# A change to a kernel

A Trainium2 kernel in raw Bass. Each change is traced through the code before it is run; then its result is given, and at the end why.

## The inputs

From the reference program:

~~~python
kernel_name = 'mk_adaln_d1_jaxref_r4_bd4b18'
~~~

The reference program's inputs, by name, type and shape:

~~~text
L0_attn_x: float32 [8, 1024, 256]
L0_attn_A: float32 [256, 256]
L0_attn_B: float32 [256, 256]
L0_attn_C: float32 [256, 256]
L0_attn_gamma: float32 [256]
L0_attn_beta: float32 [256]
L0_ffn_wf: float32 [256, 256]
L0_ffn_uf: float32 [256, 256]
L0_ffn_bf: float32 [256]
L0_ffn_wi: float32 [256, 256]
L0_ffn_ui: float32 [256, 256]
L0_ffn_bi: float32 [256]
L0_ffn_wc: float32 [256, 256]
L0_ffn_uc: float32 [256, 256]
L0_ffn_bc: float32 [256]
L0_ffn_wo: float32 [256, 256]
L0_ffn_uo: float32 [256, 256]
L0_ffn_bo: float32 [256]
L0_ffn_in_c: float32 [256]
L0_c: float32 [8, 256]
L0_wmod: float32 [256, 1536]
~~~

## The kernel

This version passes the check below. Parts that the changes do not touch are left out, as marked.

~~~python
import concourse.bass as bass
from concourse import mybir
from contextlib import ExitStack
class At:
    def __init__(self, i, c):
        self.i, self.c = i, c
    def lin(self, k, c0=0):
        c = k * self.c + c0
        return c if isinstance(self.i, int) else self.i * (2 * k) + c
    def half(self, k, back, c0=0):
        c = k * ((self.c - back) // 2) + c0
        return c if isinstance(self.i, int) else self.i * k + c
def adaln_kernel(nc, x, A, B, C, gamma, beta, wf, uf, bf, wi, ui, bi, wc, uc, bc, wo, uo, bo, in_c, cond, wmod, out):
# ... lines 14 to 19 left out
    P = 128
    NB, S, D = x.shape
    K = P // NB
    L = S // K
    H = D // P
    SKIP = 16
    PAIRS = L // 2
    SP0 = SKIP // 2
    RP1 = PAIRS - SP0
    W = 2 * D
# ... lines 30 to 34 left out
    LATE = ["wf", "wi", "wc", "uf", "ui", "uc", "wo", "uo"]
    FIRST = ["cond", "ca", "x0", "sa", "B", "x1", "x2", "wm1", "A", "x3", "wm2", "x4", "C", "x5"]
    LOADS = {3: ["bias"], 4: ["x6"], 5: ["x7", "wf"], 6: ["wi"], 7: ["wc"], 8: ["uf"], 9: ["ui"], 10: ["uc"],
             11: ["wo"], 12: ["uo"], 13: ["tabs"]}
    RAW = 12
    THREE = 8
    TB = 16
    NT = L // TB
    HT = TB // 2
    POS = TB * K
# ... lines 45 to 47 left out
    NU = NT * NB
    U0 = UNITS1 - RP1 - R1LAG
    LATE1 = {32: (0, 1), 33: (2, 3), 34: (4, 5), 35: (6, 7)}
    CSEQ = [(0, 0, 0, 7), (0, 0, 2, 7), (0, 1, 0, 8), (0, 0, 4, 8), (0, 0, 6, 8), (0, 1, 2, 9), (0, 1, 4, 10), (0, 1, 6, 11)]
    CSEQ += [(T, j, 2 * q, 8 * T + 4 + 4 * j + q) for T in range(1, NT) for j in range(2) for q in range(4)]
# ... lines 53 to 62 stand in the diff
    wmod_v = wmod.rearrange("(k p) n -> p k n", p=P)
    h_park = nc.dram_tensor("h_park", [L, P, D], f32, kind="Internal").ap()
    h_park_t = h_park.rearrange("t (b k) d -> b t k d", b=NB)
    rows_d = nc.dram_tensor("rows_d", [NB, 4, D], f32, kind="Internal").ap()
    ctx = ExitStack()
    with ctx:
        def sb(name, shape, dt=f32):
            return ctx.enter_context(nc.sbuf_tensor(name, shape, dt))
        def sem(name):
            return ctx.enter_context(nc.semaphore(name))
        ident = sb("ident", [P, P])
# ... lines 74 to 76 left out
        AT = sb("AT", [P, H, D])
        uoT = sb("uoT", [P, H, D])
        SPLIT = ["C", "wf", "wi", "wc", "uf", "ui", "uc", "wo"]
        whi = {n: sb(n + "T_hi", [P, H, D], f32r) for n in SPLIT}
        wlo = {n: sb(n + "T_lo", [P, H, D], f32r) for n in SPLIT}
# ... lines 82 to 91 left out
        state = sb("state", [P, PAIRS * W])
        hsh = sb("hsh", [P, 2, H, NB, HT, K], f32r)
        hsl = sb("hsl", [P, 2, H, NB, HT, K], f32r)
        hs = sb("hs", [P, H, NB, 4, K])
        hi = sb("hi", [P, 2, H, POS], f32r)
        lo = sb("lo", [P, 2, H, POS], f32r)
        wx = sb("wx", [P, NWX, W])
        xin = sb("xin", [P, 2, W])
# ... lines 100 to 104 left out
        cst = sb("cst", [P, H, POS])
        chi = sb("chi", [P, H, POS], f32r)
        clo = sb("clo", [P, H, POS], f32r)
        uvec = sb("uvec", [P, W])
        tA = sb("tA", [P, 2, W])
        tW = sb("tW", [P, 2, D])
# ... lines 111 to 128 left out
        again = sb("again", [1, 1], i32)
# ... lines 130 to 158 left out
        psR, psC, psT, psF, psI, psG, psW, psO = (bank(n) for n in (
            "psR", "psC", "psT", "psF", "psI", "psG", "psW", "psO"))
        BANK = {"B": psI, "A": psG, "C": psI}
# ... lines 162 to 215 left out
        s_tW = [sem(f"s_tW{i}") for i in range(2)]
        s_tG = [sem(f"s_tG{i}") for i in range(2)]
        s_h = [sem(f"s_hin{i}") for i in range(3)]
        s_r = sem("s_r")
        s_pre = sem("s_pre")
# ... lines 221 to 224 left out
        s_C = sem("s_C")
        s_z = sem("s_z")
# ... lines 227 to 245 left out
        s_lo = sem("s_lo")
# ... lines 247 to 249 left out
        s_g = sem("s_g")
# ... lines 251 to 255 left out
        s_U = sem("s_U")
        s_u = sem("s_u")
        s_W = sem("s_W")
        s_wx = sem("s_wx")
        s_ua = sem("s_ua")
        s_ot = sem("s_ot")
        s_ob = sem("s_ob")
# ... lines 263 to 268 stand in the diff
        s_oz = sem("s_oz")
        s_fin = sem("s_fin")
        s_out = sem("s_out")
        k_diff = sem("k_diff")
        k_sum = sem("k_sum")
        k_flag = sem("k_flag")
        s_apart = sem("s_apart")
        of_start = [*q_w.values(), *q_wm.values(), q_cond, q_bias, q_wT, q_whi, q_wlo, q_lT, q_lhi, q_llo, q_sig,
                    q_silu, q_scTp, q_scT, q_mod, q_tab, q_col, q_colt, q_rowT, q_cb, q_rows, q_sbc, q_wob, q_wobr, q_wobd, q_gb, q_shr, q_shc, q_bias0,
                    *a_x, *a_xp, a_stats, a_mv, a_ve, a_rstd, a_tmp, a_h, *a_park, *a_park3, a_T, a_hT,
                    a_hl, a_sc, a_B, a_xb, a_r, a_pre, a_tanh, a_end]
# ... lines 280 to 286 stand in the diff
            return list(zip(cuts, cuts[1:] + [end]))
        RUNS1 = ranges([*range(max(LOADS) + 2), *range(RP1, UNITS1)], UNITS1)
        def walk(eng, runs, unit):
# ... lines 290 to 305 left out
        def row(p, off=0, n=W):
            return state[:, bass.ds(p * W + off, n)]
        def xb_of(t, m):
            return state[:, (t // 2) * W + m * D + (t % 2) * P:(t // 2) * W + m * D + (t % 2 + 1) * P]
# ... lines 310 to 315 left out
        def tiles_of(n):
            b = n % NB
            return state[:, (n // NB) * HT * W:(n // NB + 1) * HT * W].rearrange("p (j b d) -> p j b d", j=2, b=NB)[:, :, b, :]
        def two(t):
            return t.rearrange("p (j d) -> p j d", j=2)
        def both(t):
            return t.rearrange("p (o d) -> p o d", o=1).broadcast_to([P, 2, D])
        def projected(T, j, b=None):
            return 1 + max(c for c, (t, i, first, _) in enumerate(CSEQ) if (t, i) == (T, j) and b in (None, first))
        def gb_of(o):
            i = o - LAST
            if i < 0:
# ... lines 328 to 338 stand in the diff
            eng.sem_inc(s_apart, 1)
        def rounds(eng, body, name):
            left = eng.alloc_register("rounds_" + name)
            eng.reg_mov(left, K)
            with eng.Fori(0, left) as r:
                body()
                eng.wait_ge(k_flag, 1)
                eng.reg_mov(left, eng.value_load(again[0:1, 0:1], min_val=0, max_val=K))
# ... lines 347 to 350 left out
        def _(sp):
            weights = dict(zip(("A", "B", "C", "wf", "wi", "wc", "uf", "ui", "uc", "wo", "uo"),
                               (A, B, C, wf, wi, wc, uf, ui, uc, wo, uo)))
            def load(what):
                if what == "cond":
                    sp.dma_start(cn, cond).then_inc(q_cond, 16)
                elif what == "ca":
                    sp.dma_start(wm[0][:, :, D:W], wmod_v[:, :, D:W]).then_inc(q_wm["ca"], 16)
                elif what == "sa":
                    sp.dma_start(wm[0][:, :, 0:D], wmod_v[:, :, 0:D]).then_inc(q_wm["sa"], 16)
                elif what in ("wm1", "wm2"):
                    j = int(what[2])
                    sp.dma_start(wm[j], wmod_v[:, :, j * W:(j + 1) * W]).then_inc(q_wm[what], 16)
                elif what[0] == "x":
# ... lines 365 to 368 left out
                    sp.dma_start(tile1(i), x_v[:, (SP0 + i) * W:(SP0 + i + 1) * W]).then_inc(done, 16)
                elif what == "bias":
                    for dst, src in ((bias[:, 0, :], bf), (bias[:, 1, :], bi), (bias[:, 2, :], bc), (c0[:, :], in_c)):
                        sp.dma_start(dst, src.rearrange("(m p) -> p m", p=P),
                                     allow_slow_non_contiguous=True).then_inc(q_bias, 16)
                    for dst, src in ((gamma_b, gamma), (beta_b, beta), (bo_b, bo)):
                        sp.dma_start(dst, src.rearrange("(o n) -> o n", o=1).broadcast_to([NB, D])).then_inc(q_bias, 16)
# ... lines 376 to 395 left out
            def steps(n, j):
                first = (n // NB) * TB + j * HT
                return slice(first, first + HT)
            def load_h(c):
                T, j, b, _ = CSEQ[c]
                if c >= 3:
                    sp.wait_ge(s_z, c - 2)
                for i in range(2):
                    sp.dma_start(hin[:, c % 3, i * D:(i + 1) * D],
                                 h_park_t[b + i, T * TB + j * HT:T * TB + (j + 1) * HT, :, :]).then_inc(s_h[c % 3], 16)
            def load_x(m):
                if m >= 2:
                    sp.wait_ge(s_x1, m - 1)
                for j in range(2):
                    sp.dma_start(xin[:, m % 2, j * D:(j + 1) * D],
                                 x_t[m % NB, steps(m, j), :, :]).then_inc(s_x[m % 2], 16)
                sp.dma_start(tA[:, m % 2, :],
                             rows_d[m % NB:m % NB + 1, 0:2, :].rearrange("o i d -> o (i d)").broadcast_to([P, W])
                             ).then_inc(s_tA[m % 2], 16)
            def load_w(n):
                if n == 0:
                    sp.wait_ge(q_wobd, 16)
                if n >= 2:
                    sp.wait_ge(s_wx, n - 1)
                sp.dma_start(tW[:, n % 2, :], rows_d[n % NB:n % NB + 1, 3, :].broadcast_to([P, D])).then_inc(s_tW[n % 2], 16)
            def load_g(o):
                if o >= 2:
                    sp.wait_ge(s_ob, o - 1)
                sp.dma_start(tG[:, o % 2, :], rows_d[o % NB:o % NB + 1, 2, :].broadcast_to([P, D])).then_inc(s_tG[o % 2], 16)
            def load_last():
                sp.wait_ge(s_z, len(CSEQ))
                sp.wait_ge(s_x1, NU)
                for i in range(3):
                    sp.dma_start(two(hin[:, i, :]), rows_d[2 * i:2 * i + 2, 2, :].rearrange("(o b) d -> o b d", o=1)
                                 .broadcast_to([P, 2, D])).then_inc(s_tL, 16)
                sp.dma_start(two(xin[:, 0, :]), rows_d[6:8, 2, :].rearrange("(o b) d -> o b d", o=1)
                             .broadcast_to([P, 2, D])).then_inc(s_tL, 16)
# ... lines 433 to 442 stand in the diff
            def unit2(u):
                if u == U0:
                    load_h(0)
# ... lines 446 to 451 left out
                for c, (_, _, _, at) in enumerate(CSEQ):
                    if c >= 5 and at == u + 2:
                        load_h(c)
                if has(u, ML + 1, NU - 2):
# ... lines 456 to 460 left out
                if has(u, XL, NU - 1):
                    load_w(u - XL + 1)
                if has(u, OL - 1, LAST):
                    load_g(u - OL + 1)
                if u == XL + NU - 1:
                    load_last()
                if has(u, OL, LAST):
                    store(u - OL)
                if u == OL:
                    clear(of_start)
            left = sp.alloc_register("rounds_sp")
            sp.reg_mov(left, K)
            with sp.Fori(0, left) as r:
# ... lines 474 to 479 left out
                    sp.wait_ge(a_park[i], 16 * ((PAIRS - THREE) // 2))
                sp.wait_ge(a_T, PAIRS)
                sp.wait_ge(a_tmp, 2 * PAIRS)
# ... lines 483 to 494 stand in the diff
                sp.wait_ge(s_out, 32 * NU)
                clear([s_out])
                sp.sem_inc(r_next, 1)
        @block.gpsimd
        def _(pool):
            pool.memset(ident[:, :], 0.0).then_inc(q_ident, 1)
            pool.wait_ge(q_ident, 1)
            pool.affine_select(out=ident[:, :], in_=ident[:, :], compare_op=ALU.not_equal, fill=1.0, base=0,
# ... lines 503 to 509 left out
            def tables(i):
                given = mods[:, 0:4:3, :]
                if i == 0:
                    pool.wait_ge(q_col, 2)
                    pool.tensor_scalar(signs[:, 0:2, :], given, 0.0, 2.0, ALU.is_ge, ALU.mult).then_inc(q_colt, 1)
                elif i == 1:
                    pool.wait_ge(q_colt, 1)
                    pool.tensor_scalar(signs[:, 0:2, :], signs[:, 0:2, :], -1.0, None, ALU.add).then_inc(q_colt, 1)
                elif i == 2:
                    pool.wait_ge(q_colt, 2)
                    pool.tensor_tensor(sizes[:, 0:2, :], signs[:, 0:2, :], given, ALU.mult).then_inc(q_colt, 1)
                elif i == 3:
                    pool.wait_ge(q_colt, 3)
                    pool.tensor_scalar(sizes[:, 0:2, :], sizes[:, 0:2, :], 0.25, None, ALU.max).then_inc(q_colt, 1)
                elif i == 4:
                    pool.wait_ge(q_colt, 4)
                    pool.tensor_tensor(sizes[:, 0, :], sizes[:, 0, :], signs[:, 0, :], ALU.mult).then_inc(q_colt, 1)
                    pool.tensor_tensor(rows[:, 2, :], sizes[:, 1, :], signs[:, 1, :], ALU.mult).then_inc(q_colt, 1)
                else:
                    pool.wait_ge(q_bias, 16 * 7)
                    pool.wait_ge(q_colt, 6)
                    pool.tensor_tensor(rows[:, i - 5, :], sizes[:, 0, :], (gamma_b, beta_b)[i - 5], ALU.mult).then_inc(q_colt, 1)
# ... lines 532 to 557 left out
            def unit2(u):
# ... lines 559 to 565 left out
                if norm:
                    pool.wait_ge(s_mvA, 2 * m + 2)
                    pool.tensor_tensor(veA[:, :], mvA[:, :, 1], epst[:, :], ALU.add).then_inc(s_veA, 1)
# ... lines 569 to 573 left out
                    pool.tensor_tensor(nmA[:, :], ngA[:, :], rstdA[:, :], ALU.mult).then_inc(s_nA, 1)
                if has(o, 0, LAST):
                    pool.wait_ge(s_ot, o + 1)
                    pool.wait_ge(s_tG[o % 2], 16 * (o // 2 + 1))
                    t = two(wx[:, o % NWX, :])
                    pool.tensor_tensor(t, t, both(gb_of(o)), ALU.mult).then_inc(s_ob, 1)
                if norm:
                    pool.wait_ge(s_zn, 2 * m + 2)
                    pool.tensor_tensor(two(zn[:, :]), two(zn[:, :]), both(tA[:, m % 2, 0:D]), ALU.mult).then_inc(s_zg, 1)
                if has(u, U0, PAIRS - U0) and u != ML:
                    if o >= 0:
                        pool.wait_ge(s_fin, o + 1)
                    elif norm:
                        pool.wait_ge(s_x1, m + 1)
                    low(u)
                if has(o + 1, 0, LAST):
                    if o >= 0:
                        pool.wait_ge(s_fin, o + 1)
                    pool.wait_ge(s_wx, o + 2)
                    pool.wait_ge(s_u, (o + 1) // NB + 1)
                    t = wx[:, (o + 1) % NWX, :]
                    pool.tensor_tensor(t, t, uvec[:, :], ALU.add).then_inc(s_ua, 1)
                if norm:
                    pool.wait_ge(s_mvB, 2 * m + 2)
                    pool.tensor_tensor(veB[:, :], mvB[:, :, 1], epst[:, :], ALU.add).then_inc(s_veB, 1)
                    pool.wait_ge(s_veB, m + 1)
                    pool.wait_ge(s_xn, 2 * m)
                    pool.tensor_tensor(rstdB[:, :], veB[:, :], mhalf[:, :], ALU.pow).then_inc(s_rB, 1)
                    pool.wait_ge(s_rB, m + 1)
                    pool.wait_ge(s_ngB, m + 1)
                    pool.tensor_tensor(nmB[:, :], ngB[:, :], rstdB[:, :], ALU.mult).then_inc(s_nB, 1)
# ... lines 605 to 610 stand in the diff
                    pool.wait_ge(s_ot, LAST + TANHS.index(o) + 1)
# ... lines 612 to 617 stand in the diff
                    unit2(u)
                last_outputs()
            rounds(pool, body, "pool")
        @block.scalar
        def _(act):
# ... lines 623 to 625 left out
            def weight(name):
                act.wait_ge(q_wT, EARLY.index(name) + 1)
                src = BANK[name][:, :].rearrange("p (k d) -> p k d", k=H)
                dst = whi[name] if name in whi else AT
                act.activation(dst[:, :, :], src, ACT.Copy).then_inc(q_whi, 1)
            def late(i):
                act.wait_ge(q_lT, i + 1)
                dst = whi[LATE[i]] if LATE[i] in whi else uoT
                act.activation(dst[:, :, :], LBANK[i % 2][:, :].rearrange("p (k d) -> p k d", k=H), ACT.Copy).then_inc(q_lhi, 1)
# ... lines 635 to 637 left out
            def tanhs(v, tt):
                for m in range(H):
                    act.wait_ge(a_pre, v.lin(4, -4 * R1LAG + 2 * tt + m + 1))
                    act.activation(hs[:, m, :, tt, :], by_chunk(pre[:, m * P:(m + 1) * P]), ACT.Tanh).then_inc(a_tanh, 1)
            def unit1(v, ref):
# ... lines 643 to 667 left out
                if has(ref, 1, PAIRS):
                    act.wait_ge(a_rstd, v.lin(1))
                    for tt in range(2):
                        act.wait_ge(a_tmp, v.lin(2, tt - 1))
                        h = htok(ref - 1)[:, tt * D:(tt + 1) * D]
                        act.activation(h, h, ACT.Copy, scale=rstd[:, tt:tt + 1]).then_inc(a_sc, 1)
                if ref == 3:
                    act.wait_ge(q_mod, 3)
                    act.activation(mods[:, 0:2, :], psF[0:NB, :].rearrange("b (i d) -> b i d", i=2), ACT.Copy).then_inc(q_col, 1)
# ... lines 677 to 680 left out
            def step(t):
                if t >= 4:
                    act.wait_ge(s_hsl, (t - 4) // 2 + 1)
                if t < 2 * XL:
                    for m in range(H):
                        act.wait_ge(s_pre, 2 * t + m + 1)
                        act.activation(hs[:, m, :, t % 4, :], by_chunk(pre[:, m * P:(m + 1) * P]), ACT.Tanh).then_inc(s_tanh, 1)
                else:
                    act.wait_ge(s_pre, 2 * t + 2)
                    act.activation(hs[:, :, :, t % 4, :], by_half(pre[:, :]), ACT.Tanh).then_inc(s_tanh, H)
            def high(p):
                act.wait_ge(s_tanh, 4 * p + 4)
                if p >= 8:
                    act.wait_ge(s_C, projected(p // 8 - 1, p // 4 % 2))
                j, t = p // 4 % 2, p % 4 * 2
                act.activation(pair_of(hsh[:, j], t), pair_of(hs, 2 * p % 4), ACT.Copy).then_inc(s_hsh, 1)
            def normal(dst, m, nm, rstd, done):
                for j in range(2):
                    act.activation(dst[:, j * D:(j + 1) * D], tiles_of(m)[:, j, :], ACT.Identity, bias=nm[:, j:j + 1],
# ... lines 700 to 704 left out
            def ng_of(m):
                act.wait_ge(s_mvB, 2 * m + 2)
                act.wait_ge(s_nB, m)
                act.activation(ngB[:, :], mvB[:, :, 0], ACT.Copy, scale=-1.0).then_inc(s_ngB, 1)
            def hi_of(n):
# ... lines 710 to 719 stand in the diff
                m, n, o = u - ML, u - XL, u - OL
                if u == ML + 1:
                    ng_of(0)
# ... lines 723 to 727 left out
                if has(m - 1, 1, NU - 1):
                    xn_of(m - 1)
                if has(n - 1, 0, NU) and (n - 1) % NB < NB - 1:
                    act.wait_ge(s_c, n)
                    act.activation(chi[:, :, :], cst[:, :, :], ACT.Copy).then_inc(s_chi, 1)
                if has(o, 0, LAST):
                    act.wait_ge(s_ua, o + 1)
                    act.activation(wx[:, o % NWX, :], wx[:, o % NWX, :], ACT.Tanh).then_inc(s_ot, 1)
# ... lines 736 to 738 left out
                if has(m, 0, NU):
                    act.wait_ge(s_mvA, 2 * m + 2)
                    act.wait_ge(s_nA, m)
                    act.activation(ngA[:, :], mvA[:, :, 0], ACT.Copy, scale=-1.0).then_inc(s_ngA, 1)
# ... lines 743 to 747 left out
                if u == ML:
                    for i, src in enumerate((psW[0:NB, :], psI[0:NB, 0:D])):
                        act.wait_ge(q_gb, 3 + i)
                        act.activation(shr[:, 2 * i:2 * i + 2 - i, :], src.rearrange("b (i d) -> b i d", d=D), ACT.Copy).then_inc(q_shr, 1)
                if has(n + 1, 1, NU - 1):
# ... lines 753 to 755 left out
                if has(n, NB, LAST) and n % NB == 0:
                    g = n // NB - 1
                    act.wait_ge(s_U, g + 1)
                    act.wait_ge(s_ua, NB * g)
                    act.activation(uvec[:, :], psO[:, :], ACT.Copy).then_inc(s_u, 1)
                if has(n, 0, NU):
# ... lines 762 to 765 left out
                    for i, (dst, src, fn, s) in enumerate(((psF[:, :], psF, ACT.Sigmoid, s_f), (psI[:, :], psI, ACT.Sigmoid, s_i),
                                                           (gg[:, :, :].rearrange("p m n -> p (m n)"), psG, ACT.Tanh, s_g))):
                        act.wait_ge(s_gate[i], n + 1)
                        for m_ in range(H):
                            act.activation(dst[:, m_ * POS:(m_ + 1) * POS], src[:, m_ * POS:(m_ + 1) * POS], fn,
# ... lines 771 to 789 stand in the diff
                for u in range(U0, UNITS2):
                    unit2(u)
                last_outputs()
            rounds(act, body, "act")
        @block.vector
        def _(dve):
# ... lines 796 to 798 left out
            def prepare():
                dve.wait_ge(q_sig, 1)
                dve.tensor_tensor(csig, cn, csig, ALU.mult).then_inc(q_silu, 1)
                dve.wait_ge(q_scTp, 1)
                dve.tensor_copy(scE, psR[:, 0:H * NB].rearrange("p (k b o) -> p k b o", k=H, o=1)
                                .broadcast_to([P, H, NB, K])).then_inc(q_scT, 1)
                dve.tensor_copy(scT, psR[:, 0:H * NB].rearrange("p (k b) -> p k b", k=H)).then_inc(q_scT, 1)
# ... lines 806 to 809 left out
                dve.tensor_scalar(ca1, psC[:, D:W], 1.0, None, ALU.add).then_inc(q_tab, 1)
                dve.wait_ge(q_tab, 1)
            def weight_low(i, name):
                dve.wait_ge(q_whi, EARLY.index(name) + 1)
                dve.tensor_tensor(wlo[name][:, :, :], BANK[name][:, :].rearrange("p (k d) -> p k d", k=H),
                                  whi[name][:, :, :].bitcast(f32), ALU.subtract).then_inc(q_wlo, 1)
            def split_tables():
# ... lines 817 to 823 left out
                dve.tensor_tensor(sbT_lo[:, :, :], sbT[:, :, :], sbT_hi[:, :, :].bitcast(f32), ALU.subtract).then_inc(q_sbc, 1)
# ... lines 825 to 838 left out
            def unit1(v, ref):
                rec, norm, ahead = has(ref, R1LAG, RP1), has(ref, 1, PAIRS), ref >= RP1 + R1LAG
                p = ref - RP1 - R1LAG
                src, dst = tile1(ref - 1), htok(ref - 1)
# ... lines 843 to 862 left out
                if norm:
# ... lines 864 to 874 left out
                    if 3 <= pair < THREE + 2:
                        last = max(p for p in range(min(pair, THREE)) if p % 3 == (pair % 3 if pair < THREE else pair % 2))
# ... lines 877 to 952 left out
            def unit2(u):
# ... lines 954 to 965 left out
                elif has(n - 1, 0, NU):
                    dve.wait_ge(s_i, 2 * n)
                    dve.wait_ge(s_g, 2 * n)
                    i2 = psI[:, :].rearrange("p (m n) -> p m n", m=H)
                    dve.tensor_tensor(i2, i2, gg[:, :, :], ALU.mult).then_inc(s_ig, 1)
                    dve.wait_ge(s_fc, n)
                    dve.wait_ge(s_ig, n)
                    if (n - 1) % NB == 0:
                        dve.wait_ge(s_U, (n - 1) // NB)
                    else:
                        dve.wait_ge(s_chi, n_chi(n - 2))
                    dve.tensor_tensor(cst[:, :, :], i2, gf[:, :, :], ALU.add).then_inc(s_c, 1)
                if has(m, 1, NU - 1) and m % NB:
# ... lines 979 to 981 left out
                elif here:
                    projected_tiles(here[0])
                if has(m, 1, NU - 1) and m % NB == 0:
                    mean_var(m)
                if has(n - 1, 0, NU) and (n - 1) % NB < NB - 1:
                    dve.wait_ge(s_chi, n_chi(n - 1))
                    dve.tensor_tensor(clo[:, :, :], cst[:, :, :], chi[:, :, :].bitcast(f32), ALU.subtract).then_inc(s_clo, 1)
# ... lines 989 to 998 left out
                if u == ML + 1:
                    dve.wait_ge(q_gb, 1)
                    dve.tensor_tensor(rows[:, 3, :], psG[0:NB, 0:D], bo_b, ALU.add).then_inc(q_wobr, 1)
# ... lines 1002 to 1010 stand in the diff
                                      bias[:, :, :].rearrange("p n (m o) -> p n m o", o=1).broadcast_to([P, 3, H, NB]),
                                      ALU.add).then_inc(q_bias0, 1)
                if has(m, 1, NU - 1):
                    scaled_rows(m)
                if has(o, 0, LAST):
                    dve.wait_ge(s_ob, o + 1)
                    dve.tensor_tensor(tiles_of(o), two(wx[:, o % NWX, :]), tiles_of(o), ALU.add).then_inc(s_fin, 1)
                if has(m, 1, NU - 1):
                    row_stats(m)
                if has(n, 0, NU):
                    dve.wait_ge(s_f, 2 * n + 2)
                    prev = cst[:, :, :]
# ... lines 1023 to 1031 stand in the diff
                    dve.wait_ge(k_diff, 1)
                    near = hs[:, 0, 0:4, :, :].rearrange("p b t k -> p (b t k)")
                    dve.tensor_scalar(near, pre[:, :], -TOL, None, ALU.is_ge).then_inc(k_diff, 1)
                    dve.wait_ge(k_diff, 2)
                    dve.scalar_tensor_tensor(pre[:, :], pre[:, :], TOL, near, ALU.is_le, ALU.mult).then_inc(k_diff, 1)
                    dve.wait_ge(k_diff, 3)
                    dve.reduce_sum(cnt[:, :], pre[:, :], AX.X).then_inc(k_diff, 1)
                if u == PAIRS + 9:
                    dve.wait_ge(k_sum, 1)
                    dve.tensor_scalar(miss[:, :], psT[0:1, 0:1], P * D - 0.5, float(K), ALU.is_lt, ALU.mult).then_inc(k_diff, 1)
                    dve.wait_ge(k_diff, 5)
                    dve.tensor_copy(again[:, :], miss[:, :]).then_inc(k_flag, 1)
            def last_state():
                for m in range(H):
                    dve.wait_ge(s_i, 2 * NU - 1 + m)
                    dve.wait_ge(s_g, 2 * NU - 1 + m)
                    i2 = psI[:, m * POS:(m + 1) * POS]
                    dve.tensor_tensor(i2, i2, gg[:, m, :], ALU.mult).then_inc(s_ig, 1)
                    dve.wait_ge(s_fc, NU)
                    dve.wait_ge(s_ig, NU + m)
                    dve.wait_ge(s_chi, n_chi(NU - 2))
                    dve.tensor_tensor(cst[:, m, :], i2, gf[:, m, :], ALU.add).then_inc(s_cl, 1)
            def last_outputs():
# ... lines 1055 to 1071 stand in the diff
                walk(dve, RUNS1, unit1)
                dve.wait_ge(a_xb, PAIRS)
                for u in range(U0, UNITS2):
                    unit2(u)
# ... lines 1076 to 1078 left out
        def _(pe):
            pe.wait_ge(q_ident, 7)
            def table(what, ps, first):
                pe.wait_ge(q_wm[what], 16)
                for k in range(H):
                    last = pe.matmul(ps, scE[:, k, :, :].rearrange("p b n -> p (b n)"), wm[0][:, k, first:first + D],
                                     start=(k == 0), stop=(k == H - 1))
                last.then_inc(q_mod, 1)
            def batch_rows(j):
                pe.wait_ge(q_wm[f"wm{j}"], 16)
                pe.wait_ge(q_scT, 2)
                for k in range(H):
                    last = pe.matmul((psF, psR)[j - 1][0:NB, :], scT[:, k, :], wm[j][:, k, :], start=(k == 0), stop=(k == H - 1))
                last.then_inc(q_mod, 1)
            def batch_columns():
                pe.wait_ge(q_col, 2)
                pe.wait_ge(q_whi, 2)
                for i in range(2):
                    for m in range(H):
                        at = (i * H + m) * NB
                        last = pe.transpose(psG[:, at:at + NB], mods[:, 2 - i, m * P:(m + 1) * P], ident[0:NB, 0:NB])
                last.then_inc(q_rowT, 1)
            def transposes(bank, name):
                pe.wait_ge(q_w[name], 16)
                for k in range(H):
                    for m in range(H):
                        ins = pe.transpose(bank[:, k * D + m * P:k * D + (m + 1) * P],
                                           raw[name][:, m, k * P:(k + 1) * P], ident[:, :])
# ... lines 1107 to 1122 left out
            def prepare():
                pe.wait_ge(q_silu, 1)
                for k in range(H):
                    last = pe.transpose(psR[:, k * NB:(k + 1) * NB], csig[:, k * P:(k + 1) * P], ident[0:NB, 0:NB])
# ... lines 1127 to 1142 left out
            def unit1(v, ref):
# ... lines 1144 to 1155 left out
                def times_b(back, first, end):
# ... lines 1157 to 1166 left out
                    for n in range(first, end):
                        m, k = n // (3 * H), n // 3 % H
                        w, h = ((whi, hmT_hi), (whi, hmT_lo), (wlo, hmT_hi))[n % 3]
                        ps = (psW, psO)[(ref - back) % 2]
                        last = pe.matmul(ps[:, m * 2 * P:(m + 1) * 2 * P], w["B"][:, k, m * P:(m + 1) * P],
# ... lines 1172 to 1181 left out
                if has(ref, 2, PAIRS):
# ... lines 1183 to 1185 left out
                    for tt in range(2):
                        pe.wait_ge(a_h, v.lin(2, tt - 3))
                        for m in range(H):
                            last = pe.transpose((psT, psC)[ref % 2][:, m * 2 * P + tt * P:m * 2 * P + (tt + 1) * P],
# ... lines 1190 to 1202 left out
            def step(t):
                separate = t < 2 * XL
                for k in range(H):
# ... lines 1206 to 1209 left out
                    for m in range(H):
                        if separate and k == 0 and m == 1 and t > 0:
                            pe.wait_ge(s_pre, 2 * t)
                        ps = (psR, psF)[m][:, 0:P] if separate else psR[:, m * P:(m + 1) * P]
                        ins = pe.matmul(ps, AT[:, k, m * P:(m + 1) * P], hs[:, k, :, (t - 1) % 4, :],
                                        start=(k == 0 and (separate or m == 0)),
                                        stop=(k == H - 1 and (separate or m == H - 1)), skip_group_check=True)
# ... lines 1217 to 1220 left out
            def project(c, first=0, end=2):
                T, j, b, _ = CSEQ[c]
# ... lines 1223 to 1227 left out
                if c >= 2:
                    pe.wait_ge(s_z, c - 1)
                ps = (psC, psO)[c % 2]
                if c % 2 and c >= 15:
                    pe.wait_ge(s_u, (c - 15) // 8 + 1)
                for i in range(first, end):
                    n = 0
                    for k in range(H):
# ... lines 1236 to 1242 stand in the diff
                n = 0
                for m in range(H):
                    for k in range(H):
                        for w, xx in ((whi, xhi), (whi, xlo), (wlo, xhi)):
                            n += 1
                            last = pe.matmul(ps[:, at + m * columns:at + (m + 1) * columns],
                                             w[name][:, k, m * P:(m + 1) * P], xx[:, k, :],
                                             start=(start and n == 1), stop=(stop and n == 6 * H), skip_group_check=True)
                return last
            def gate_x(n, i):
                if n == 0 and i == 0:
                    pe.wait_ge(s_pre, 4 * XL)
# ... lines 1255 to 1257 left out
                    pe.wait_ge(q_bias0, 1)
                if i == 0:
                    pe.wait_ge(s_hi, 2 * n + 2)
# ... lines 1261 to 1267 stand in the diff
                if i == 0:
                    pe.wait_ge(s_chi, n_chi(n - 1))
                    pe.wait_ge(s_clo, n_chi(n - 1))
                split3((psF, psI, psG)[i], ("uf", "ui", "uc")[i], chi[:, :, :], clo[:, :, :], False, True).then_inc(s_gate[i], 1)
            def tokens(m):
                pe.wait_ge(s_xn, 2 * m + 2)
                if m > 0:
                    pe.wait_ge(s_hi, 2 * m)
                    pe.wait_ge(s_lo, 2 * m)
                for k in range(H):
                    for j in range(2):
                        last = pe.transpose(psT[:, k * POS + j * P:k * POS + (j + 1) * P],
# ... lines 1280 to 1300 stand in the diff
                pe.wait_ge(s_z, min(8 * g + 14, 8 * NT))
# ... lines 1302 to 1308 stand in the diff
                pe.wait_ge(q_llo, len(LATE) - 1)
                pe.wait_ge(q_sbc, 5)
                pe.wait_ge(a_xb, PAIRS)
                n = 0
                for k in range(H):
                    for s, w in ((sbT_hi, whi), (sbT_hi, wlo), (sbT_lo, whi)):
                        n += 1
                        last = pe.matmul(psG[0:NB, 0:D], s[:, k, :], w["wo"][:, k, :], start=(n == 1), stop=(n == 3 * H))
                last.then_inc(q_gb, 1)
            def shift_row(i):
                ps = (psW[0:NB, 0:D], psW[0:NB, D:W], psI[0:NB, 0:D])[i]
                n = 0
                for name, shi, slo in ((("wf", "wi", "wc")[i], sbT_hi, sbT_lo), (("uf", "ui", "uc")[i], c0z_hi, c0z_lo)):
                    for k in range(H):
                        for w, few in ((whi, shi), (whi, slo), (wlo, shi)):
                            n += 1
                            last = pe.matmul(ps, few[:, k, :], w[name][:, k, :], start=(n == 1), stop=(n == 12))
                last.then_inc(q_gb, 1)
            def shift_columns():
                pe.wait_ge(q_shr, 2)
                for i in range(3):
                    for m in range(H):
                        at = D + (i * H + m) * NB
                        last = pe.transpose(psI[:, at:at + NB], shr[:, i, m * P:(m + 1) * P], ident[0:NB, 0:NB])
                last.then_inc(q_shc, 1)
            def unit2(u):
                n = u - XL
                x, rec = has(n, 0, NU), has(u, U0, PAIRS - U0)
                here = [c for c in range(len(CSEQ)) if CSEQ[c][3] == u]
# ... lines 1338 to 1344 left out
                elif here:
# ... lines 1346 to 1361 left out
                if x:
                    gate_x(n, 1)
                if has(n, 0, NU - 1):
# ... lines 1365 to 1392 stand in the diff
                for u in range(U0, UNITS2):
                    unit2(u)
                last_outputs()
# ... lines 1396 to 1415 left out
~~~

## The check

Each version is built for the chip and then run in the instruction-level simulator with its race detector on. The run must end, and the outputs must be finite and agree with the reference within bounds. A version can fail by a data race, a semaphore race, a deadlock, NaN or inf, wrong values, a read of memory that it has not written, or a refusal by the build. The simulator fills memory that was never written with NaN and refuses most reads of bytes that still belong to an earlier tile.

## Change 1, to the kernel above

~~~diff
--- before.py
+++ after.py
@@ -53,10 +53,10 @@
     UNITS2 = NU + XL + 1
     NWX = 11
     LAST = NU - NB
-    ON_POOL = (LAST, LAST + 2, NU - 1)
+    ON_POOL = (LAST, LAST + 2)
     HELD = NU - 4
-    TANHS = (LAST + 1, LAST, LAST + 3, LAST + 2, *range(HELD, NU))
-    STORES = (LAST + 1, LAST, LAST + 3, LAST + 4, LAST + 2, LAST + 5, LAST + 6, LAST + 7)
+    ON_DVE = (LAST + 1, LAST + 3, HELD, HELD + 1, HELD + 2)
+    TANHS = (LAST + 1, LAST + 3, LAST, HELD, LAST + 2, HELD + 1, HELD + 2)
     x_v = x.rearrange("b (k t) d -> (b k) (t d)", k=K)
     x_t = x.rearrange("b (k t) d -> b t k d", k=K)
     out_t = out.rearrange("b (k t) d -> b t k d", k=K)
@@ -263,6 +263,7 @@
         s_cl = sem("s_cl")
         s_Ul = sem("s_Ul")
         s_uz = sem("s_uz")
+        s_up = sem("s_up")
         s_ub = sem("s_ub")
         s_fp = sem("s_fp")
         s_tL = sem("s_tL")
@@ -280,7 +281,7 @@
         of_middle = [*s_x, *s_tA, *s_tW, *s_h, s_r, s_pre, s_tanh, s_hsh, s_hsl, s_skip, s_C, s_z, s_stA, s_mvA, s_veA, s_rA, s_ngA, s_nA,
                      s_zn, s_xg, s_zg, s_x1, s_stB, s_mvB, s_veB, s_rB, s_ngB, s_nB, s_xn, s_T, s_hi, s_lo, *s_gate,
                      s_f, s_i, s_g, s_fc, s_ig, s_c, s_chi, s_clo, k_diff, k_sum]
-        of_end = [s_U, s_u, s_W, s_wx, s_ua, s_ot, s_ob, s_cl, s_Ul, s_uz, s_ub, s_oz, s_tL, s_fin, s_fp, *s_tG, k_flag, s_apart]
+        of_end = [s_U, s_u, s_W, s_wx, s_ua, s_ot, s_ob, s_cl, s_Ul, s_uz, s_up, s_ub, s_oz, s_tL, s_fin, s_fp, *s_tG, k_flag, s_apart]
         r_over = sem("r_over")
         r_next = sem("r_next")
         def ranges(cuts, end):
@@ -328,11 +329,20 @@
                 return tG[:, o % 2, :]
             return hin[:, i // 2, i % 2 * D:(i % 2 + 1) * D] if i < 6 else xin[:, 0, (i - 6) * D:(i - 5) * D]
         def sum_of(o):
-            return wx[:, o % NWX, :] if o < HELD else (psC, psR, psO, psW)[o - HELD][:, :]
+            return wx[:, o % NWX, :] if o < HELD else (psC, psO, psW, psR)[o - HELD][:, :]
         def tanh_of(o):
             if o < LAST or o in ON_POOL:
                 return wx[:, o % NWX, :]
             return {LAST + 1: psF, LAST + 3: psI}[o][:, :] if o < HELD else sum_of(o)
+        def split_of(n, few, state_of):
+            if n < NU - 2:
+                return few[:, n % 2, :, :]
+            i = (n - NU + 2) * H * POS
+            return state_of[:, 0].rearrange("p m b t k -> p (m b t k)")[:, i:i + H * POS].rearrange("p (k n) -> p k n", k=H)
+        def hi_at(n):
+            return split_of(n, hi, hsh)
+        def lo_at(n):
+            return split_of(n, lo, hsl)
         def n_chi(n):
             return n - n // NB + 1
         def apart(eng):
@@ -433,10 +443,8 @@
             def store(o):
                 if o < LAST:
                     sp.wait_ge(s_fin, o + 1)
-                elif o in ON_POOL:
-                    sp.wait_ge(s_fp, ON_POOL.index(o) + 1)
                 else:
-                    sp.wait_ge(s_fin, LAST + len([i for i in range(LAST, o + 1) if i not in ON_POOL]))
+                    sp.wait_ge(s_fin, LAST + ON_DVE.index(o) + 1)
                 for j in range(2):
                     sp.dma_start(out_t[o % NB, steps(o, j), :, :],
                                  tiles_of(o)[:, j, :]).then_inc(s_out, 16)
@@ -483,12 +491,14 @@
                 sp.wait_ge(q_rows, 16)
                 for u in range(U0, UNITS2):
                     unit2(u)
+                sp.wait_ge(k_flag, 1)
+                sp.reg_mov(left, sp.value_load(again[0:1, 0:1], min_val=0, max_val=K))
                 sp.wait_ge(s_Ul, 2)
                 clear(of_middle)
-                sp.wait_ge(k_flag, 1)
-                sp.reg_mov(left, sp.value_load(again[0:1, 0:1], min_val=0, max_val=K))
-                for o in STORES:
+                for o in ON_DVE:
                     store(o)
+                sp.wait_ge(s_fin, LAST + len(ON_DVE) + 1)
+                sp.dma_start(out_t[(NU - 1) % NB, steps(NU - 1, 0), :, :], tiles_of(NU - 1)[:, 0, :]).then_inc(s_out, 16)
                 sp.wait_ge(r_over, r * 4 + 4)
                 apart(sp)
                 clear(of_end)
@@ -605,6 +615,9 @@
                 if has(m, 1, NU - 2):
                     xg_of(m + 1)
             def last_outputs():
+                pool.wait_ge(s_u, NT + 1)
+                for o in ON_POOL:
+                    pool.tensor_tensor(sum_of(o), sum_of(o), uvec[:, :], ALU.add).then_inc(s_up, 1)
                 pool.wait_ge(s_tL, 16 * 4)
                 for i, o in enumerate(ON_POOL):
                     t = two(tanh_of(o))
@@ -612,6 +625,11 @@
                     pool.tensor_tensor(t, t, both(gb_of(o)), ALU.mult).then_inc(s_ob, 1)
                     pool.wait_ge(s_ob, LAST + i + 1)
                     pool.tensor_tensor(tiles_of(o), t, tiles_of(o), ALU.add).then_inc(s_fp, 1)
+                t = wx[:, (NU - 1) % NWX, D:W]
+                pool.wait_ge(s_ot, LAST + len(TANHS) + 1)
+                pool.tensor_tensor(t, t, gb_of(NU - 1), ALU.mult).then_inc(s_ob, 1)
+                pool.wait_ge(s_ob, LAST + len(ON_POOL) + 1)
+                pool.tensor_tensor(tiles_of(NU - 1)[:, 1, :], t, tiles_of(NU - 1)[:, 1, :], ALU.add).then_inc(s_fp, 1)
             def body():
                 walk(pool, RUNS1, unit1)
                 for u in range(U0, UNITS2):
@@ -710,10 +728,12 @@
                 act.wait_ge(s_T, n + 1)
                 if n == 0:
                     act.wait_ge(q_cb, 2)
-                if n >= 2:
+                if n >= NU - 2:
+                    act.wait_ge(s_C, len(CSEQ))
+                elif n >= 2:
                     act.wait_ge(s_W, n - 1)
                 for k in range(H):
-                    act.activation(hi[:, n % 2, k, :], psT[:, k * POS:(k + 1) * POS], ACT.Copy,
+                    act.activation(hi_at(n)[:, k, :], psT[:, k * POS:(k + 1) * POS], ACT.Copy,
                                    scale=cb1T[:, k, n % NB:n % NB + 1]).then_inc(s_hi, 1)
             def unit2(u):
                 rec = has(u, U0, PAIRS - U0)
@@ -771,19 +791,33 @@
                                            bias=biasT[:, i, m_, n % NB:n % NB + 1]).then_inc(s, 1)
                 if has(m, 1, NU - 1):
                     ng_of(m)
+            def last_steps(j):
+                return slice((NT - 1) * TB + j * HT, (NT - 1) * TB + (j + 1) * HT)
+            def store(i):
+                act.wait_ge(s_fp, i + 1)
+                for j in range(2):
+                    act.dma_start(out_t[ON_POOL[i] % NB, last_steps(j), :, :], tiles_of(ON_POOL[i])[:, j, :]).then_inc(s_out, 16)
             def last_outputs():
                 act.wait_ge(s_ua, LAST)
-                for j, src in enumerate((psF, psG)):
+                for j, src in enumerate((psF, psT)):
                     act.wait_ge(s_Ul, j + 1)
                     act.activation(uvec[:, j * D:(j + 1) * D], src[:, 0:D], ACT.Copy).then_inc(s_u, 1)
                 for i, o in enumerate(TANHS):
-                    if o < HELD:
-                        act.wait_ge(s_uz, i + 1)
-                        src = tanh_of(o)
+                    if o in ON_POOL:
+                        act.wait_ge(s_up, ON_POOL.index(o) + 1)
+                    elif o < HELD:
+                        act.wait_ge(s_uz, ON_DVE.index(o) + 1)
                     else:
                         act.wait_ge(s_ub, o - HELD + 1)
-                        src = sum_of(o)
-                    act.activation(tanh_of(o), src, ACT.Tanh).then_inc(s_ot, 1)
+                    act.activation(tanh_of(o), tanh_of(o), ACT.Tanh).then_inc(s_ot, 1)
+                    if o == HELD + 1:
+                        store(0)
+                act.wait_ge(s_ub, 4)
+                act.activation(wx[:, (NU - 1) % NWX, D:W], psR[:, D:W], ACT.Tanh).then_inc(s_ot, 1)
+                act.activation(psR[:, 0:D], psR[:, 0:D], ACT.Tanh).then_inc(s_ot, 1)
+                store(1)
+                act.wait_ge(s_fp, len(ON_POOL) + 1)
+                act.dma_start(out_t[(NU - 1) % NB, last_steps(1), :, :], tiles_of(NU - 1)[:, 1, :]).then_inc(s_out, 16)
             def body():
                 prepare()
                 walk(act, RUNS1, unit1)
@@ -1002,9 +1036,9 @@
                 if has(n + 1, 0, NU):
                     dve.wait_ge(s_hi, 2 * n + 4)
                     for k in range(H):
-                        dve.scalar_tensor_tensor(lo[:, (n + 1) % 2, k, :], psT[:, k * POS:(k + 1) * POS],
+                        dve.scalar_tensor_tensor(lo_at(n + 1)[:, k, :], psT[:, k * POS:(k + 1) * POS],
                                                  cb1T[:, k, (n + 1) % NB:(n + 1) % NB + 1],
-                                                 hi[:, (n + 1) % 2, k, :].bitcast(f32), ALU.mult, ALU.subtract).then_inc(s_lo, 1)
+                                                 hi_at(n + 1)[:, k, :].bitcast(f32), ALU.mult, ALU.subtract).then_inc(s_lo, 1)
                 if u == XL - 1:
                     dve.wait_ge(q_shc, 1)
                     dve.tensor_tensor(biasT[:, :, :, :], psI[:, D:D + 3 * H * NB].rearrange("p (n m b) -> p n m b", n=3, m=H),
@@ -1023,9 +1057,19 @@
                     if n % NB == 0:
                         prev = c0[:, :].rearrange("p (m o) -> p m o", o=1).broadcast_to([P, H, POS])
                     dve.tensor_tensor(gf[:, :, :], psF[:, :].rearrange("p (m n) -> p m n", m=H), prev, ALU.mult).then_inc(s_fc, 1)
-                    dve.wait_ge(s_W, n + 1)
-                    dve.wait_ge(s_tW[n % 2], 16 * (n // 2 + 1))
-                    dve.tensor_tensor(two(sum_of(n)), two(sum_of(n) if n >= HELD else psW[:, :]), both(tW[:, n % 2, :]), ALU.add).then_inc(s_wx, 1)
+                    if n < HELD:
+                        dve.wait_ge(s_W, n + 1)
+                        dve.wait_ge(s_tW[n % 2], 16 * (n // 2 + 1))
+                        dve.tensor_tensor(two(sum_of(n)), two(psW[:, :]), both(tW[:, n % 2, :]), ALU.add).then_inc(s_wx, 1)
+                    elif n < NU - 1:
+                        if n == HELD:
+                            dve.wait_ge(s_z, len(CSEQ))
+                        elif n == HELD + 1:
+                            dve.wait_ge(s_u, NT - 1)
+                        else:
+                            dve.wait_ge(s_wx, HELD)
+                        dve.wait_ge(s_tW[n % 2], 16 * (n // 2 + 1))
+                        dve.tensor_copy(two(sum_of(n)), both(tW[:, n % 2, :])).then_inc(s_wx, 1)
                 if u == PAIRS + 8:
                     dve.wait_ge(s_hsl, PAIRS)
                     dve.tensor_tensor(by_half(pre[:, :]), hs[:, :, :, (L - 1) % 4, :], by_half(h_end[:, :]), ALU.subtract).then_inc(k_diff, 1)
@@ -1055,17 +1099,22 @@
                 for j in range(2):
                     dve.wait_ge(s_u, NT + j)
                     half = slice(j * D, (j + 1) * D)
-                    for o in TANHS[0:4]:
+                    for o in ON_DVE[0:2]:
                         last = dve.tensor_tensor(tanh_of(o)[:, half], uvec[:, half], sum_of(o)[:, half], ALU.add)
                         if j:
                             last.then_inc(s_uz, 1)
                 dve.wait_ge(s_tL, 16 * 4)
-                for i, o in enumerate(o for o in range(LAST, NU) if o not in ON_POOL):
+                for i, o in enumerate(ON_DVE):
                     t = two(tanh_of(o))
                     dve.wait_ge(s_ot, LAST + TANHS.index(o) + 1)
                     dve.tensor_tensor(t, t, both(gb_of(o)), ALU.mult).then_inc(s_oz, 1)
                     dve.wait_ge(s_oz, i + 1)
                     dve.tensor_tensor(tiles_of(o), t, tiles_of(o), ALU.add).then_inc(s_fin, 1)
+                t = psR[:, 0:D]
+                dve.wait_ge(s_ot, LAST + len(TANHS) + 2)
+                dve.tensor_tensor(t, t, gb_of(NU - 1), ALU.mult).then_inc(s_oz, 1)
+                dve.wait_ge(s_oz, len(ON_DVE) + 1)
+                dve.tensor_tensor(tiles_of(NU - 1)[:, 0, :], t, tiles_of(NU - 1)[:, 0, :], ALU.add).then_inc(s_fin, 1)
             def body():
                 prepare()
                 dve.tensor_copy(hs[:, :, :, 1, :], by_half(h_skip[:, :])).then_inc(a_end, 1)
@@ -1236,7 +1285,7 @@
                         for h, w in ((hsh, whi), (hsh, wlo), (hsl, whi)):
                             n += 1
                             last = pe.matmul(ps[:, i * D:(i + 1) * D], h[:, j, k, b + i, :, :].rearrange("p t k -> p (t k)"), w["C"][:, k, :],
-                                             start=(n == 1), stop=(n == 3 * H))
+                                             start=(n == 1 and i == 0), stop=(n == 3 * H), skip_group_check=True)
                 if end == 2:
                     last.then_inc(s_C, 1)
             def split3(ps, name, xhi, xlo, start, stop, at=0, columns=POS):
@@ -1261,7 +1310,7 @@
                     pe.wait_ge(s_lo, 2 * n + 2)
                 if n > 0:
                     pe.wait_ge((s_fc, s_c, s_g)[i], (n, n, 2 * n)[i])
-                last = split3((psF, psI, psG)[i], ("wf", "wi", "wc")[i], hi[:, n % 2, :, :], lo[:, n % 2, :, :], True, n % NB == 0)
+                last = split3((psF, psI, psG)[i], ("wf", "wi", "wc")[i], hi_at(n), lo_at(n), True, n % NB == 0)
                 if n % NB == 0:
                     last.then_inc(s_gate[i], 1)
             def gate_c(n, i):
@@ -1280,21 +1329,21 @@
                                             xn2[:, j * D + k * P:j * D + (k + 1) * P], ident[:, :])
                 last.then_inc(s_T, 1)
             def times_wo(n):
-                if n > 0:
-                    pe.wait_ge(s_wx, n)
-                ps = psW
-                if n >= HELD:
+                if n < HELD:
+                    if n > 0:
+                        pe.wait_ge(s_wx, n)
+                    ps = psW
+                else:
+                    if n < NU - 1:
+                        pe.wait_ge(s_wx, n + 1)
                     ps = sum_of(n)
-                    pe.wait_ge(s_z, len(CSEQ))
-                    pe.wait_ge(s_pre, 2 * L)
-                    pe.wait_ge(s_u, NT - 1)
                 for j in range(2):
                     c = 0
                     for k in range(H):
-                        for h, w in ((hi, whi), (hi, wlo), (lo, whi)):
+                        for h, w in ((hi_at(n), whi), (hi_at(n), wlo), (lo_at(n), whi)):
                             c += 1
-                            last = pe.matmul(ps[:, j * D:(j + 1) * D], h[:, n % 2, k, j * P:(j + 1) * P], w["wo"][:, k, :],
-                                             start=(c == 1 and j == 0), stop=(c == 3 * H), skip_group_check=True)
+                            last = pe.matmul(ps[:, j * D:(j + 1) * D], h[:, k, j * P:(j + 1) * P], w["wo"][:, k, :],
+                                             start=(n < HELD and c == 1 and j == 0), stop=(c == 3 * H), skip_group_check=True)
                 last.then_inc(s_W, 1)
             def times_uo(g):
                 pe.wait_ge(s_c, NB * (g + 1))
@@ -1302,7 +1351,7 @@
                 for j in range(2):
                     for k in range(H):
                         last = pe.matmul(psO[:, j * D:(j + 1) * D], cst[:, k, j * P:(j + 1) * P], uoT[:, k, :],
-                                         start=(k == 0), stop=(k == H - 1))
+                                         start=(k == 0 and j == 0), stop=(k == H - 1), skip_group_check=True)
                 last.then_inc(s_U, 1)
             def shift_wo():
                 pe.wait_ge(q_lhi, len(LATE))
@@ -1365,28 +1414,43 @@
                     tokens(n + 1)
                 if has(n, NB, NU - NB) and n % NB == 0:
                     times_uo(n // NB - 1)
-                if x:
+                if x and n < HELD:
                     times_wo(n)
+                if n == NU - 1:
+                    pe.wait_ge(s_pre, 2 * L)
+                    pe.wait_ge(s_tW[n % 2], 16 * (n // 2 + 1))
                 if u == PAIRS + 9:
                     pe.wait_ge(k_diff, 4)
                     pe.matmul(psT[0:1, 0:1], cnt[:, :], ones[:, :], start=True, stop=True).then_inc(k_sum, 1)
                 if x and n % NB:
                     for i in range(3):
                         gate_c(n, i)
+            def add_u(o):
+                for j in range(2):
+                    if o == HELD:
+                        pe.wait_ge(s_u, NT + j)
+                    last = pe.matmul(sum_of(o)[:, j * D:(j + 1) * D], ident[:, :], uvec[:, j * D:(j + 1) * D],
+                                     start=False, stop=True, skip_group_check=True)
+                last.then_inc(s_ub, 1)
             def last_outputs():
-                for j, dst in enumerate((psF, psG)):
-                    for k in range(H):
-                        pe.wait_ge(s_cl, k + 1)
-                        last = pe.matmul(dst[:, 0:D], cst[:, k, j * P:(j + 1) * P], uoT[:, k, :], start=(k == 0), stop=(k == H - 1))
-                    last.then_inc(s_Ul, 1)
-                pe.wait_ge(s_wx, NU)
+                times_wo(HELD)
+                for k in range(H):
+                    pe.wait_ge(s_cl, k + 1)
+                    for j, dst in enumerate((psF, psT)):
+                        last = pe.matmul(dst[:, 0:D], cst[:, k, j * P:(j + 1) * P], uoT[:, k, :],
+                                         start=(k == 0), stop=(k == H - 1), skip_group_check=True)
+                        if k == H - 1:
+                            last.then_inc(s_Ul, 1)
+                times_wo(HELD + 1)
+                add_u(HELD)
+                times_wo(HELD + 2)
+                add_u(HELD + 1)
                 for j in range(2):
-                    pe.wait_ge(s_u, NT + j)
-                    for o in range(HELD, NU):
-                        last = pe.matmul(sum_of(o)[:, j * D:(j + 1) * D], ident[:, :], uvec[:, j * D:(j + 1) * D],
-                                         start=False, stop=True, skip_group_check=True)
-                        if j:
-                            last.then_inc(s_ub, 1)
+                    pe.matmul(psR[:, j * D:(j + 1) * D], ident[:, :], tW[:, (NU - 1) % 2, :], start=(j == 0), stop=False,
+                              skip_group_check=True)
+                times_wo(NU - 1)
+                add_u(HELD + 2)
+                add_u(NU - 1)
             def body():
                 prepare()
                 walk(pe, RUNS1, unit1)
~~~

### Trace

1. Hunks in order.
 - Constants: `ON_POOL` = (LAST, LAST+2). `ON_DVE` has five entries, `TANHS` seven, and `STORES` goes.
 - New semaphore `s_up`, added to `of_end`.
 - `sum_of` for HELD.. becomes psC, psO, psW, psR. `split_of`, `hi_at` and `lo_at` put tiles NU-2 and NU-1 into `hsh[:,0]` and `hsl[:,0]`.
 - SP: `store` uses `ON_DVE`, the `k_flag` read moves ahead of `s_Ul`, and half of NU-1 is stored.
 - Pool: adds `uvec` to two wx tiles and finishes half 1 of NU-1.
 - ACT: `hi_of` waits on `s_C` for the last two tiles; psT replaces psG; new tanh order; ACT issues stores.
 - DVE: `lo_at`; copies of tW into psC, psO, psW; new last outputs.
 - PE: single `start` in `project` and `times_uo`; `times_wo` from HELD on moves to the end; `add_u`.

2. Sizes: `rows_d[6:8]` gives NB=8, so K=16; D=256, W=512, H=2, POS=256, NU=8·NT, HELD=NU-4. `hsh[:,0]` holds 2·8·8·16=2048 columns per partition. Tile NU-2 takes 0:512 and NU-1 takes 512:1024. The merge is contiguous and the type stays f32r.

3. Can ACT overwrite `hsh[:,0]` while a projection still reads it? `act.wait_ge(s_C, len(CSEQ))` comes first, and `s_C` is raised by each projection's last matmul. DVE's `hsl` write follows `s_hi`, which ACT raises after that wait. Slots hi[0] and hi[1] then keep tiles HELD and HELD+1 to the end. Tile NU-3 waits `s_W` ≥ NU-4 = HELD, exactly the number of `times_wo` calls left in unit2, so no wait asks for more.

4. Accumulation with `start=False` on DVE-seeded banks is the delicate point: the Trainium skill's PSUM page says a VectorE write leaves the written bits alone, and a matmul adds only where the bit is set.
 - psC: before, `start=(n == 1)` at i=1 would have cleared half 0's bits. Now `start=(n == 1 and i == 0)` clears the bank once, half 0 sets its bits, and half 1 overwrites on clear bits and sets its own. All 512 columns end up set, over 128 partitions.
 - psO: its last writer is project c=8NT-1 (odd), same pattern. That call waits `s_u` ≥ (8NT-16)//8+1 = NT-1, so it follows the last in-loop `times_uo`.
 - psW: `times_wo(HELD-1)` starts only at j=0, so both halves are set.
 - psR: PE seeds it with `ident` times tW, `start=(j == 0)`; half 1 finds clear bits and overwrites.
 All four sums therefore add.

5. Is DVE's seed copy ordered against earlier users? At HELD it waits `s_z` ≥ len(CSEQ), so both psC and psO projections have been read; this also covers HELD+1, whose own wait is `s_u` ≥ NT-1 (ACT's read of psO). At HELD+2 it waits `s_wx` ≥ HELD, its own read of psW. PE waits `s_wx` ≥ n+1 before each of these three banks.
 For psR, PE waits `s_pre` ≥ 2L. Its `s_tW[1]` count is 16·NU/2, matching NU/2 odd loads. `load_w(NU-1)` needs `s_wx` ≥ NU-2, which DVE gives after tile NU-3; the new total is NU-1, enough.

6. psT instead of psG for the last U. Earlier readers are ACT hi and DVE lo of tile NU-1; `gate_x(NU-1,0)` waits for both. The count matmul at u=PAIRS+9 also writes psT[0,0], and DVE reads it for `miss`. Could PE overwrite it before that read? `ng_of(0)` at ML+1, `mean_var` after a projection at u=8T+8, and `tokens(n+1)` fit ML=8 and XL=10, though the defining lines are left out. Then PAIRS+9 = NU+9 is the unit n=NU-1, before `last_state`. DVE waits `k_diff` ≥ 5 after the read and only later raises `s_cl`, for which PE waits. Ordered, on that inference.

7. Clears. SP clears `of_middle` after `s_Ul` ≥ 2. PE's new `s_pre` and `s_tW` waits lie in unit2, DVE's `s_z`/`s_tW` waits precede `last_state`, and ACT's `s_C` wait is in `hi_of`. All are before `s_Ul`. Later waits (`s_wx`, `s_u`, `s_up`, `s_ub`, `s_ot`, `s_fp`) are in `of_end`, cleared after `r_over`.

8. Tail counts. `s_u` reaches NT-1+2 = NT+1; pool waits NT+1. ACT order:
 - LAST+1 on `s_uz` 1, LAST+3 on 2.
 - LAST on `s_up` 1, HELD on `s_ub` 1, LAST+2 on `s_up` 2, HELD+1 on `s_ub` 2.
 - `store(0)` on `s_fp` 1, which needs `s_ot` LAST+3, already issued.
 - HELD+2 on `s_ub` 3, then `s_ub` 4 for NU-1.
 Pool waits `s_ot` LAST+8, DVE LAST+9; the two final tanhs give those. PE needs only `s_u` and `s_wx`, so there is no cycle. DVE's `s_fin` reaches LAST+6, as SP waits. `s_out` sums to 32·LAST + 5·32 + 16 + 2·32 + 16 = 32·NU.

9. Bytes in the tail. Pool's wx reads of LAST and LAST+2 follow `s_u` ← `s_Ul` ← PE's `s_wx` ≥ HELD+1, so DVE's writes have landed. The wx slot of NU-1 last held tile NU-12; pool waited `s_fin` ≥ LAST-1 before `s_up`, and ACT waits `s_up`. DVE writes psF half 0 only after ACT's psF read raised `s_u` to NT, while ACT has moved on to psT, another bank. ACT's two psR reads are in one queue and DVE waits for the second.

10. Legality. Pool touches wx, uvec, hin, xin and state: no PSUM. Each DVE op has one PSUM input at most. PSUM writes are fp32. ACT may issue plain DMAs. One semaphore is added; the total cannot be formed from the printed lines.

11. Weighing: no fault was followed to a failure. The riskiest access is the unstarted accumulation onto seeded psC and psO, closed by `start=(n == 1 and i == 0)`; second is psT reuse, closed by `k_diff` ≥ 5 before `s_cl`. The forecast is a pass.

Verdict before the run: it passes the check (chance of passing: 81 in 100).

### Result

The version passed the check. It also gave the right result on a Trainium2 chip.

## Why change 1 passed

A near version failed with a data race:

~~~text
PsumBankConflict: PSUM bank conflict (core 0): PE WRITE(psG) and the earlier Activation READ(psG) both use PSUM bank 5, partitions 0-31, and nothing orders them: the earlier instruction is Activation instruction #859 and engine PE is only synchronized with Activation instructions through #858.
Prior Instruction I-3817 : ACT Activation out=[dt.float32@gg_set+256:[[512, 128], [1, 256]]] in=[dt.float32@psG_set+256:[[512, 128], [1, 256]], dt.float32@biasT_set+47:[[48, 128], [1, 1]], 1, 0] func=ActivationFunctionType.Tanh  update:S[s_g]++1
[cut]
~~~

From that version to this one:

~~~diff
--- before.py
+++ after.py
@@ -800,5 +800,5 @@
             def last_outputs():
                 act.wait_ge(s_ua, LAST)
-                for j, src in enumerate((psF, psG)):
+                for j, src in enumerate((psF, psT)):
                     act.wait_ge(s_Ul, j + 1)
                     act.activation(uvec[:, j * D:(j + 1) * D], src[:, 0:D], ACT.Copy).then_inc(s_u, 1)
@@ -1437,5 +1437,5 @@
                 for k in range(H):
                     pe.wait_ge(s_cl, k + 1)
-                    for j, dst in enumerate((psF, psG)):
+                    for j, dst in enumerate((psF, psT)):
                         last = pe.matmul(dst[:, 0:D], cst[:, k, j * P:(j + 1) * P], uoT[:, k, :],
                                          start=(k == 0), stop=(k == H - 1), skip_group_check=True)
~~~

The risky place is the first turn of the k loop in PE's `last_outputs`. At k=0 it waits only `pe.wait_ge(s_cl, k + 1)`, that is s_cl ≥ 1, and then writes both destinations. DVE raises the first s_cl in `last_state` after `dve.wait_ge(s_g, 2 * NU - 1 + m)` with m=0, so only the first of the two final tanh reads of psG is known to be finished.

The near version wrote psG there. Its message names that gap: PE's write against the Activation Tanh reading `psG_set+256`, with PE synchronised only through #858 and the read being #859. The write covers columns 0 to 255 and the read starts at 256, but both use bank 5. The rule, from the message and the Trainium skill's PSUM page, is that two engines in one bank and quadrant need ordering even at different columns.

Here `(psF, psT)` replaces it in PE's write and ACT's read. psT's last tile readers are covered by PE's waits on s_hi and s_lo in `gate_x`. The `miss` read of psT precedes DVE's s_cl, if `last_state` follows it. psF is covered by `dve.wait_ge(s_fc, NU)`. Before the change psG was safe because its whole psF loop, with the wait for s_cl ≥ 2, came first.

The trace in hindsight. The forecast was right. Step 6 decided it: it listed psT's ACT and DVE readers and the count matmul, and ordered them before PE's write. One slip, without effect, is in step 8: it says that PE needs only `s_u` and `s_wx`, but the k loop in PE's `last_outputs` also waits on `s_cl`, which DVE raises in `last_state`; the run ended, so no cycle came of it. It did not notice that the k loop moved outside the j loop, so that the second bank is written after s_cl ≥ 1 instead of 2, which is why psG had to go; nor did it check psF's last reader, `gf`. Step 6 rested on ML=8 and XL=10, whose defining lines are left out; the pass is consistent with that. The pass also settles the seeded accumulation of step 4, in the simulator and, for the result, on the chip. The semaphore total that step 10 could not form was accepted.

To carry over. When a loop interchange lets a matmul start after the first of several increments, check every reader of each destination bank against that earlier count, including readers of other columns of the bank.
